# Second-layer weight transposes: PSUM bank assignment and the order of work around them on ScalarE, VectorE and TensorE

A Trainium2 kernel in raw Bass, reviewed for correctness before it was run.

## The reference

~~~python
import numpy as np
import jax
import jax.numpy as jnp
def _softmax(x, axis=-1):
    return jax.nn.softmax(x, axis=axis)
def _gelu(x):
    return jax.nn.gelu(x, approximate=True)
def _silu(x):
    return jax.nn.silu(x)
def _sigmoid(x):
    return jax.nn.sigmoid(x)
def _layernorm(x, axis=-1, eps=1e-05):
    m = jnp.mean(x, axis=axis, keepdims=True)
    v = jnp.var(x, axis=axis, keepdims=True)
    return (x - m) / jnp.sqrt(v + eps)
def _scatter_add(tgt, idx, src, axis=0):
    return tgt.at[idx].add(src)
def _segment_sum(src, seg, n):
    return jax.ops.segment_sum(src, seg, n)
kernel_name = 'mk_gnn_preln_d2_gnn_r32_da72ae'
def setup_inputs(seed: int=0):
    np.random.seed(seed)
    _w = jnp.asarray
    def _rec_inputs():
        import jax
        import jax.numpy as jnp
        _gk = jax.random.key(seed)
        x = -0.0002928 + 1 * jax.random.normal(jax.random.fold_in(_gk, 1), (256, 512), jnp.float32)
        src = jax.random.randint(jax.random.fold_in(_gk, 2), (8192,), 0, 256, jnp.int32)
        dst = jax.random.randint(jax.random.fold_in(_gk, 3), (8192,), 0, 256, jnp.int32)
        _o = jnp.argsort(dst, stable=True)
        src = src[_o]
        dst = dst[_o]
        return (x, src, dst)
    x, src, dst = _rec_inputs()
    def _L0_gnn_setup():
        import jax, jax.numpy as jnp
        import numpy as np
        N = 256
        D = 512
        E = 8192
        STEPS = 3
        key = jax.random.key(seed)
        k1, k2, k3 = jax.random.split(key, 3)
        x = jax.random.normal(k1, (N, D), dtype=jnp.float32)
        edge_index = jax.random.randint(k2, (2, E), 0, N, dtype=jnp.int32)
        W = jax.random.normal(k3, (D, D), dtype=jnp.float32) / np.sqrt(D)
        b = jnp.zeros((D,), dtype=jnp.float32)
        diffusion_weights = jnp.ones((STEPS + 1,), dtype=jnp.float32) / (STEPS + 1)
        return {'x': x, 'edge_index': edge_index, 'W': W, 'b': b, 'diffusion_weights': diffusion_weights}
    _L0_gnn_all = _L0_gnn_setup()
    _L0_gnn_in = {k: v for k, v in _L0_gnn_all.items() if k in ('W', 'b', 'diffusion_weights')}
    del _L0_gnn_all
    def _L1_gnn_setup():
        import jax, jax.numpy as jnp
        import numpy as np
        NUM_NODES = 256
        NUM_EDGES = 8192
        IN_C = 512
        OUT_C = 512
        key = jax.random.key(seed)
        k1, k2, k3, k4 = jax.random.split(key, 4)
        x = jax.random.normal(k1, (NUM_NODES, IN_C), dtype=jnp.float32)
        edge_index = jax.random.randint(k2, (2, NUM_EDGES), 0, NUM_NODES, dtype=jnp.int64)
        W = jax.random.normal(k3, (OUT_C, IN_C), dtype=jnp.float32) * (1.0 / np.sqrt(IN_C))
        b = jax.random.normal(k4, (OUT_C,), dtype=jnp.float32) * 0.01
        return {'x': x, 'edge_index': edge_index, 'W': W, 'b': b}
    _L1_gnn_all = _L1_gnn_setup()
    _L1_gnn_in = {k: v for k, v in _L1_gnn_all.items() if k in ('W', 'b')}
    del _L1_gnn_all
    return {'x': x, 'src': src, 'dst': dst, 'L0_gnn_W': _L0_gnn_in['W'], 'L0_gnn_b': _L0_gnn_in['b'], 'L0_gnn_diffusion_weights': _L0_gnn_in['diffusion_weights'], 'L1_gnn_W': _L1_gnn_in['W'], 'L1_gnn_b': _L1_gnn_in['b']}
def reference(x, src, dst, L0_gnn_W, L0_gnn_b, L0_gnn_diffusion_weights, L1_gnn_W, L1_gnn_b):
    import jax
    import jax.numpy as jnp
    def _L0_gnn_ref(x, edge_index, W, b, diffusion_weights):
        import jax, jax.numpy as jnp
        import numpy as np
        N = 256
        D = 512
        E = 8192
        STEPS = 3
        h = x @ W + b
        row, col = (edge_index[0], edge_index[1])
        adj = jnp.zeros((N, N), dtype=h.dtype)
        adj = adj.at[row, col].set(1.0)
        adj = adj.at[col, row].set(1.0)
        adj = adj + jnp.eye(N, dtype=h.dtype)
        row_sum = adj.sum(axis=1, keepdims=True)
        adj = adj / jnp.maximum(row_sum, 1.0)
        out = diffusion_weights[0] * h
        cur = h
        for i in range(STEPS):
            cur = adj @ cur
            out = out + diffusion_weights[i + 1] * cur
        return jax.nn.relu(out)
    def _L1_gnn_ref(x, edge_index, W, b):
        import jax, jax.numpy as jnp
        import numpy as np
        NUM_NODES = 256
        NUM_EDGES = 8192
        IN_C = 512
        OUT_C = 512
        n = x.shape[0]
        loop = jnp.arange(n, dtype=edge_index.dtype)
        rows = jnp.concatenate([edge_index[0], loop])
        cols = jnp.concatenate([edge_index[1], loop])
        adj = jnp.zeros((n, n), dtype=jnp.float32).at[rows, cols].set(1.0)
        deg = adj.sum(axis=1)
        deg_inv_sqrt = jnp.where(deg > 0, jax.lax.rsqrt(jnp.maximum(deg, 1e-30)), 0.0)
        norm = deg_inv_sqrt[:, None] * adj * deg_inv_sqrt[None, :]
        h = x @ W.T + b
        return norm @ h
    edge_index = jnp.stack([src, dst])
    h = jnp.maximum(_layernorm(x, axis=-1), 0.0)
    x = x + _L0_gnn_ref(h, edge_index, L0_gnn_W, L0_gnn_b, L0_gnn_diffusion_weights)
    h = jnp.maximum(_layernorm(x, axis=-1), 0.0)
    x = x + _L1_gnn_ref(h, edge_index, L1_gnn_W, L1_gnn_b)
    return x
_drawn_inputs = setup_inputs
def setup_inputs(seed=0):
    import zlib
    import numpy as np
    out = dict(_drawn_inputs(seed))
    spreads = {'L0_gnn_b': (0.0, 0.1), 'L0_gnn_diffusion_weights': (0.25, 0.6)}
    factors = {'L1_gnn_b': 6.683}
    for name, (base, spread) in spreads.items():
        noise = np.random.default_rng([zlib.crc32(name.encode()), seed]).standard_normal(out[name].shape)
        drawn = base * np.exp(spread * noise) if base else spread * noise
        out[name] = jnp.asarray(drawn.astype(out[name].dtype))
    for name, factor in factors.items():
        out[name] = (out[name] * factor).astype(out[name].dtype)
    return out
~~~

## The kernel before

This version passed the check below.

~~~python
from contextlib import ExitStack
import concourse.bass as bass
from concourse import mybir
F32 = mybir.dt.float32
BF16 = mybir.dt.bfloat16
FP16 = mybir.dt.float16
FP8 = mybir.dt.float8e5
I32 = mybir.dt.int32
U16 = mybir.dt.uint16
ALU = mybir.AluOpType
ACT = mybir.ActivationFunctionType
P = 128
EPS = 1e-5
def gnn_kernel(nc: bass.Bass, x, src, dst, w0, b0, dw, w1, b1, out):
    N, D = x.shape
    E = src.shape[0]
    NB = N // P
    DB = D // P
    CH = E // P
    BATCH = 8
    NBATCH = CH // BATCH
    GROUP_OF = [0, 0, 0, 1, 1, 1, 2, 2]
    NG = GROUP_OF[-1] + 1
    FOLD = 4096.0
    ONE8, FOLD8 = 60.0, 108.0
    ROUND = 1.5 * 2.0 ** 23 * FOLD
    assert NB == 2 and len(GROUP_OF) == NBATCH
    assert max(GROUP_OF.count(g) for g in range(NG)) * BATCH * P < FOLD
    assert GROUP_OF.count(NG - 1) * BATCH * P <= FOLD / 2
    HALF = D // 2
    WARMUP = 36
    SCALE = 256.0
    SA, SB = 8, 16
    TA, TB = 8, 8
    with ExitStack() as ctx:
        def sb(name, shape, dt):
            return ctx.enter_context(nc.sbuf_tensor(name, shape, dt))
        def sem(name):
            return ctx.enter_context(nc.semaphore(name))
        bank = [ctx.enter_context(nc.psum_tensor(f"bank{i}", [P, 512], F32)) for i in range(8)]
        count_ps = [bank[0], bank[1], bank[0]]
        h0T_ps = [bank[2], bank[3]]
        h_ps = [bank[4], bank[5]]
        sym_ps = [bank[6], bank[7]]
        m2_ps = [bank[6], bank[7]]
        m3_ps = [bank[0], bank[1]]
        small_ps = bank[7]
        z0_ps = bank[6]
        z1_ps = [bank[0], bank[1]]
        w1T_ps = [bank[2], bank[3], bank[2], bank[1]]
        g_ps = [bank[4], bank[5], bank[6], bank[7]]
        PIECES = [(0, slice(0, D // 2), bank[0]), (0, slice(D // 2, D), bank[3]), (1, slice(0, D // 2), bank[4]),
                  (1, slice(D // 2, D - P), bank[5]), (1, slice(D - P, D), bank[6])]
        idx = sb("idx", [P, 2, CH], I32)
        x_sb = sb("x_sb", [P, NB, D], F32)
        w0_sb = sb("w0_sb", [P, DB, D], F32)
        w1_sb = sb("w1_sb", [P, DB, D], F32)
        b0_row = sb("b0_row", [P, D], F32)
        b1_row = sb("b1_row", [P, D], F32)
        dw_sb = sb("dw_sb", [P, 4], F32)
        iota_lo = sb("iota_lo", [P, SB], U16)
        iota_hi = sb("iota_hi", [P, SA, 2], U16)
        ident = sb("ident", [P, P], F32)
        ident_bf = sb("ident_bf", [P, P], BF16)
        eye = sb("eye", [P, NB, N], BF16)
        ones = sb("ones", [P, 1], BF16)
        eps = sb("eps", [P, 1], F32)
        field = sb("field", [P, 4, CH, 2], U16)
        parity = sb("parity", [P, 2, CH, 2], U16)
        upper = sb("upper", [P, CH, 2], BF16)
        byte_s = sb("byte_s", [P, CH, 2], BF16)
        shift_d = sb("shift_d", [P, CH, 2], BF16)
        byte_d = sb("byte_d", [P, CH, 2], BF16)
        hi_s = sb("hi_s", [P, CH, SA, 2], BF16)
        lo_s = sb("lo_s", [P, CH, SB], BF16)
        lov_s = sb("lov_s", [P, CH, SB], BF16)
        hi_d = sb("hi_d", [P, CH, TA, 2], BF16)
        lo_d = sb("lo_d", [P, CH, TB], BF16)
        lov_d = sb("lov_d", [P, CH, TB], BF16)
        hot_s = sb("hot_s", [P, CH, N // 2], U16)
        hot_d = sb("hot_d", [P, CH, P // 2], U16)
        rounded = sb("rounded", [P, NG, N], F32)
        low = sb("low", [P, N], BF16)
        flags = sb("flags", [P, NG - 1, NB, N], BF16)
        prior = flags[:, NG - 2]
        own = sb("own", [P, NB, N], BF16)
        prior_eye = sb("prior_eye", [P, NB, N], BF16)
        total = sb("total", [P, NB, N], BF16)
        absent = sb("absent", [P, NB, N], BF16)
        loop = sb("loop", [P, NB, N], BF16)
        adj = sb("adj", [P, NB, N], BF16)
        rowsum = sb("rowsum", [P, NB], F32)
        deg256 = sb("deg256", [P, NB], F32)
        e256 = sb("e256", [P, NB], F32)
        e_hi = sb("e_hi", [P, NB], FP16)
        e_lo = sb("e_lo", [P, NB], F32)
        einv = sb("einv", [P, NB], F32)
        ea = sb("ea", [P, 2, NB, N], FP16)
        em = sb("em", [P, 2, NB, N], FP16)
        w0deg = sb("w0deg", [P, NB], F32)
        dws = sb("dws", [P, 2], F32)
        diag_w0 = sb("diag_w0", [P, NB, P], F32)
        adj_w1 = sb("adj_w1", [P, NB, N], F32)
        poly_b = sb("poly_b", [P, NB, N], F32)
        poly = sb("poly", [P, NB, N], F32)
        deg = sb("deg", [P, NB], F32)
        droot = sb("droot", [P, NB], F32)
        dinv = sb("dinv", [P, NB], F32)
        dpart = sb("dpart", [P, 3, NB], BF16)
        drest = sb("drest", [P, 2, NB], F32)
        rowsq = sb("rowsq", [P, NB], F32)
        dscale = sb("dscale", [P, NB], F32)
        dscaled = sb("dscaled", [P, NB], F32)
        dbias = sb("dbias", [P, NB], F32)
        igain = sb("igain", [P, NB], F32)
        dout = sb("dout", [P, NB], F32)
        beta = sb("beta", [P, NB], F32)
        scratch = sb("scratch", [P, 5, D], F32)
        negmean = sb("negmean", [P, 2, NB], F32)
        sumsq = sb("sumsq", [P, 2, NB], F32)
        std = sb("std", [P, NB], F32)
        rstd = sb("rstd", [P, NB], F32)
        usum = sb("usum", [P, 1], F32)
        stat1_sb = sb("stat1_sb", [P, 2, 6], F32)
        mv = sb("mv", [P, 2], F32)
        gain = sb("gain", [P, NB], F32)
        h0 = sb("h0", [P, NB, D], F32)
        h0T = sb("h0T", [P, NB, DB, P], F32)
        w1T = sb("w1T", [P, DB, D], F32)
        hw = sb("hw", [P, NB, D], F32)
        xd = sb("xd", [P, NB, D], F32)
        u = sb("u", [P, NB, D], F32)
        centred = sb("centred", [P, NB, D], F32)
        h1 = sb("h1", [P, 2, NB, D], FP16)
        gT = sb("gT", [P, DB, N], F32)
        x1 = sb("x1", [P, NB, D], F32)
        rest = sb("rest", [P, NB, D], F32)
        o_sb = sb("o_sb", [P, NB, D], F32)
        src_in, dst_in, dw_in, b0_in, b1_in = (sem(n) for n in ("src_in", "dst_in", "dw_in", "b0_in", "b1_in"))
        x_in = [sem(f"x_in{m}") for m in range(NB)]
        w0_in = [sem(f"w0_in{k}") for k in range(3)]
        w1_in = sem("w1_in")
        iota_ok, ident_ok, eye_ok, const_ok = (sem(n) for n in ("iota_ok", "ident_ok", "eye_ok", "const_ok"))
        zero_ok, identb_ok = sem("zero_ok"), sem("identb_ok")
        own_low, own_high = sem("own_low"), sem("own_high")
        fields_ok, bytes_ok, halves_ok, lov_ok = (sem(n) for n in ("fields_ok", "bytes_ok", "halves_ok", "lov_ok"))
        parity_ok, act_bytes = sem("parity_ok"), sem("act_bytes")
        hot_ok = sem("hot_ok")
        counted, rounded_ok, decoded, low_ok = (sem(n) for n in ("counted", "rounded_ok", "decoded", "low_ok"))
        negmean0, sumsq0, std0, rstd0, h0_ok = (sem(n) for n in ("negmean0", "sumsq0", "std0", "rstd0", "h0_ok"))
        h0T_done, h0T_ok, w1T_done, w1T_act, w1T_dve = (
            sem(n) for n in ("h0T_done", "h0T_ok", "w1T_done", "w1T_act", "w1T_dve"))
        hw_done, hw_ok = sem("hw_done"), sem("hw_ok")
        sym_done, adj_ok, deg256_ok, e256_ok, ehi_ok, elo_ok = (
            sem(n) for n in ("sym_done", "adj_ok", "deg256_ok", "e256_ok", "ehi_ok", "elo_ok"))
        eahi_act = sem("eahi_act")
        prior_eye_ok, total_ok, absent_ok, loop_ok = (
            sem(n) for n in ("prior_eye_ok", "total_ok", "absent_ok", "loop_ok"))
        eahi_ok, ealo_ok, einv_ok, m2_done, emhi_ok, emlo_ok, m3_done = (
            sem(n) for n in ("eahi_ok", "ealo_ok", "einv_ok", "m2_done", "emhi_ok", "emlo_ok", "m3_done"))
        diag_ok, adjw_ok, polya_ok, polyb_ok, poly_ok, w0deg_ok, dws_ok, xd_ok = (
            sem(n) for n in ("diag_ok", "adjw_ok", "polya_ok", "polyb_ok", "poly_ok", "w0deg_ok", "dws_ok", "xd_ok"))
        deg_done, deg_ok, droot_ok, dinv_ok, dpart_ok, beta_done, beta_ok, dscale_ok, rowsq_ok, dbias_ok, dout_ok = (
            sem(n) for n in ("deg_done", "deg_ok", "droot_ok", "dinv_ok", "dpart_ok", "beta_done", "beta_ok",
                             "dscale_ok", "rowsq_ok", "dbias_ok", "dout_ok"))
        z_done, u_ok, negmean1, sumsq1, stat1, mv1, igain_ok, gain_ok = (
            sem(n) for n in ("z_done", "u_ok", "negmean1", "sumsq1", "stat1", "mv1", "igain_ok", "gain_ok"))
        centred_act, centred_dve = sem("centred_act"), sem("centred_dve")
        h1hi_ok, h1lo_ok, g_done, gT_act, gT_dve = (sem(n) for n in ("h1hi_ok", "h1lo_ok", "g_done", "gT_act", "gT_dve"))
        x1_ok, rest_ok, o_done, o_ok, stored = (sem(n) for n in ("x1_ok", "rest_ok", "o_done", "o_ok", "stored"))
        block = ctx.enter_context(nc.Block())
        @block.sync
        def _(sp):
            sp.dma_start(idx[:, 0, :], src.rearrange("(p c) -> p c", p=P)).then_inc(src_in, 16)
            for m in range(NB):
                sp.dma_start(x_sb[:, m, :], x[m * P:(m + 1) * P, :]).then_inc(x_in[m], 16)
            w0_v = w0.rearrange("(k p) n -> p k n", p=P)
            for i, blocks in enumerate((slice(0, 1), slice(1, 2), slice(2, DB))):
                sp.dma_start(w0_sb[:, blocks], w0_v[:, blocks]).then_inc(w0_in[i], 16)
            sp.dma_start(b0_row[:], b0.rearrange("(a d) -> a d", a=1).broadcast_to([P, D])).then_inc(b0_in, 16)
            sp.dma_start(w1_sb[:], w1.rearrange("(k p) n -> p k n", p=P)).then_inc(w1_in, 16)
            sp.dma_start(b1_row[:], b1.rearrange("(a d) -> a d", a=1).broadcast_to([P, D])).then_inc(b1_in, 16)
            for i, (m, cols, _) in enumerate(PIECES):
                sp.wait_ge(o_ok, i + 1)
                sp.dma_start(out[m * P:(m + 1) * P, cols], o_sb[:, m, cols]).then_inc(stored, 16)
            sp.wait_ge(stored, 16 * len(PIECES))
        @block.gpsimd
        def _(pool):
            pool.memset(ident_bf[:], 0.0).then_inc(zero_ok, 1)
            pool.wait_ge(zero_ok, 1)
            pool.affine_select(ident_bf[:], ident_bf[:], pattern=[[1, P]], compare_op=ALU.not_equal, fill=1.0,
                               base=0, channel_multiplier=-1).then_inc(identb_ok, 1)
            pool.iota(iota_lo[:], [[1, SB]], base=0, channel_multiplier=0,
                      allow_small_or_imprecise_dtypes=True).then_inc(iota_ok, 1)
            pool.iota(iota_hi[:], [[1, SA], [0, 2]], base=0, channel_multiplier=0,
                      allow_small_or_imprecise_dtypes=True).then_inc(iota_ok, 1)
            pool.memset(ident[:], 0.0).then_inc(zero_ok, 1)
            pool.memset(eye[:], 0.0).then_inc(zero_ok, 1)
            pool.memset(ones[:], 1.0).then_inc(const_ok, 1)
            pool.memset(eps[:], EPS).then_inc(const_ok, 1)
            pool.wait_ge(zero_ok, 3)
            pool.affine_select(ident[:], ident[:], pattern=[[1, P]], compare_op=ALU.not_equal, fill=1.0,
                               base=0, channel_multiplier=-1).then_inc(ident_ok, 1)
            pool.affine_select(eye[:], eye[:], pattern=[[-P, NB], [1, N]], compare_op=ALU.not_equal, fill=1.0,
                               base=0, channel_multiplier=-1).then_inc(eye_ok, 1)
            pool.wait_ge(eye_ok, 1)
            pool.wait_ge(decoded, NG - 1)
            pool.tensor_tensor(prior_eye[:], prior, eye[:], ALU.add).then_inc(prior_eye_ok, 1)
            pool.wait_ge(prior_eye_ok, 1)
            pool.wait_ge(own_low, 1)
            pool.wait_ge(own_high, 1)
            pool.tensor_tensor(total[:], own[:], prior_eye[:], ALU.add).then_inc(total_ok, 1)
            for m in range(NB):
                pool.wait_ge(adjw_ok, m + 1)
                pool.wait_ge(diag_ok, m + 1)
                own_cols = adj_w1[:, m, m * P:(m + 1) * P]
                pool.tensor_tensor(own_cols, own_cols, diag_w0[:, m], ALU.add).then_inc(polya_ok, 1)
            pool.tensor_tensor(rowsq[:], rowsum[:], rowsum[:], ALU.mult).then_inc(rowsq_ok, 1)
            pool.wait_ge(deg_ok, 1)
            pool.tensor_scalar(dscale[:], deg[:], SCALE ** -2, None, ALU.mult).then_inc(dscale_ok, 1)
            pool.wait_ge(rowsq_ok, 1)
            pool.wait_ge(dscale_ok, 1)
            pool.tensor_scalar(dscaled[:], dscale[:], 1.0 / D, None, ALU.mult)
            pool.tensor_tensor(dbias[:], rowsq[:], dscale[:], ALU.mult).then_inc(dbias_ok, 1)
            pool.wait_ge(dbias_ok, 1)
            pool.tensor_scalar(dbias[:], dbias[:], EPS, None, ALU.mult).then_inc(dbias_ok, 1)
            pool.wait_ge(dinv_ok, 1)
            pool.tensor_copy(dpart[:, 0], dinv[:]).then_inc(dpart_ok, 1)
            pool.tensor_scalar(dout[:], dinv[:], 1.0 / SCALE, None, ALU.mult).then_inc(dout_ok, 1)
            pool.wait_ge(dpart_ok, 1)
            pool.tensor_tensor(drest[:, 0], dinv[:], dpart[:, 0], ALU.subtract).then_inc(dpart_ok, 1)
            pool.wait_ge(dpart_ok, 2)
            pool.tensor_copy(dpart[:, 1], drest[:, 0]).then_inc(dpart_ok, 1)
            pool.wait_ge(dpart_ok, 3)
            pool.tensor_tensor(dpart[:, 2], drest[:, 0], dpart[:, 1], ALU.subtract).then_inc(dpart_ok, 1)
        @block.scalar
        def _(act):
            act.dma_start(idx[:, 1, :], dst.rearrange("(p c) -> p c", p=P)).then_inc(dst_in, 16)
            act.dma_start(dw_sb[:], dw.rearrange("(a d) -> a d", a=1).broadcast_to([P, 4])).then_inc(dw_in, 16)
            act.preload_act_table(ACT.Sqrt)
            act.wait_ge(parity_ok, 1)
            act.activation(shift_d[:], parity[:, 1], ACT.Copy, scale=255.0, bias=1.0).then_inc(act_bytes, 1)
            act.activation(byte_s[:], parity[:, 0], ACT.Copy, scale=255.0 * ONE8, bias=ONE8).then_inc(act_bytes, 1)
            def centre0(m):
                act.wait_ge(x_in[m], 16)
                act.activation(scratch[:, m], x_sb[:, m], ACT.Copy, scale=-1.0 / D,
                               accum_out=negmean[:, 0, m:m + 1]).then_inc(negmean0, 1)
                act.wait_ge(negmean0, m + 1)
                for c in range(2):
                    half = slice(c * HALF, (c + 1) * HALF)
                    act.activation(h0[:, m, half], x_sb[:, m, half], ACT.Relu,
                                   bias=negmean[:, 0, m:m + 1]).then_inc(h0_ok, 1)
            def deviation0(m):
                act.activation(scratch[:, NB + m], x_sb[:, m], ACT.Square, bias=negmean[:, 0, m:m + 1],
                               accum_out=sumsq[:, 0, m:m + 1]).then_inc(sumsq0, 1)
            def take_h0(m):
                for c in range(2):
                    act.wait_ge(h0T_done, 2 * m + c + 1)
                    act.activation(h0T[:, m, 2 * c:2 * c + 2].rearrange("p k n -> p (k n)"), h0T_ps[c][:, 0:2 * P],
                                   ACT.Copy).then_inc(h0T_ok, 1)
            centre0(0)
            take_h0(0)
            centre0(1)
            for m in range(NB):
                deviation0(m)
            act.wait_ge(sumsq0, NB)
            act.wait_ge(const_ok, 2)
            act.activation(std[:], sumsq[:, 0], ACT.Sqrt, scale=1.0 / D, bias=eps[:, 0:1]).then_inc(std0, 1)
            take_h0(1)
            def take_w1(k):
                act.wait_ge(w1T_done, k + 1)
                act.activation(w1T[:, k], w1T_ps[k][:, :], ACT.Copy).then_inc(w1T_act, 1)
            for g in range(NG - 1):
                act.wait_ge(counted, g + 1)
                act.activation(rounded[:, g], count_ps[g][:, 0:N], ACT.Copy, bias=ROUND).then_inc(rounded_ok, 1)
            act.wait_ge(rounded_ok, NG)
            act.activation(own[:, 1], rounded[:, NG - 1], ACT.Copy, bias=-ROUND).then_inc(own_high, 1)
            act.wait_ge(dw_in, 16)
            act.wait_ge(adj_ok, 1)
            act.activation(adj_w1[:, 0], adj[:, 0], ACT.Copy, scale=dw_sb[:, 1:2]).then_inc(adjw_ok, 1)
            act.wait_ge(adj_ok, NB)
            act.activation(w0deg[:], rowsum[:], ACT.Copy, scale=dw_sb[:, 0:1]).then_inc(w0deg_ok, 1)
            act.wait_ge(e256_ok, 1)
            act.activation(ea[:, 0, 1], adj[:, 1], ACT.Copy, scale=e256[:, 1:2]).then_inc(eahi_act, 1)
            act.activation(adj_w1[:, 1], adj[:, 1], ACT.Copy, scale=dw_sb[:, 1:2]).then_inc(adjw_ok, 1)
            def diagonal(m):
                act.activation(diag_w0[:, m], eye[:, m, m * P:(m + 1) * P], ACT.Copy,
                               scale=w0deg[:, m:m + 1]).then_inc(diag_ok, 1)
            act.wait_ge(eye_ok, 1)
            act.wait_ge(w0deg_ok, 1)
            diagonal(0)
            for m in range(NB):
                act.wait_ge(m2_done, m + 1)
                act.wait_ge(einv_ok, 1)
                act.activation(em[:, 0, m], m2_ps[m][:, 0:N], ACT.Copy, scale=einv[:, m:m + 1]).then_inc(emhi_ok, 1)
            diagonal(1)
            act.wait_ge(total_ok, 1)
            act.activation(absent[:], total[:], ACT.Relu, scale=-1.0, bias=1.0).then_inc(absent_ok, 1)
            act.wait_ge(absent_ok, 1)
            act.activation(loop[:], absent[:], ACT.Copy, scale=-1.0, bias=1.0).then_inc(loop_ok, 1)
            act.wait_ge(deg_ok, 1)
            act.activation(droot[:], deg[:], ACT.Sqrt).then_inc(droot_ok, 1)
            for m in range(NB):
                act.activation(xd[:, m], x_sb[:, m], ACT.Copy, scale=rowsum[:, m:m + 1]).then_inc(xd_ok, 1)
            take_w1(0)
            def value(m, c):
                half = slice(c * HALF, (c + 1) * HALF)
                act.wait_ge(gain_ok, m + 1)
                if (m, c) == (0, 1):
                    act.wait_ge(centred_act, 1)
                else:
                    act.wait_ge(centred_dve, m + c + 1)
                act.activation(h1[:, 0, m, half], centred[:, m, half], ACT.Copy,
                               scale=gain[:, m:m + 1]).then_inc(h1hi_ok, 1)
            act.wait_ge(u_ok, 1)
            act.activation(negmean[:, 1, 0:1], usum[:], ACT.Copy, scale=-1.0 / D).then_inc(negmean1, 1)
            act.wait_ge(negmean1, 1)
            act.activation(scratch[:, 2 * NB], u[:, 0], ACT.Square, bias=negmean[:, 1, 0:1],
                           accum_out=sumsq[:, 1, 0:1]).then_inc(sumsq1, 1)
            act.wait_ge(dbias_ok, 2)
            act.wait_ge(sumsq1, 1)
            act.activation(igain[:, 0:1], sumsq[:, 1, 0:1], ACT.Sqrt, scale=dscaled[:, 0:1],
                           bias=dbias[:, 0:1]).then_inc(igain_ok, 1)
            act.activation(centred[:, 0, HALF:D], u[:, 0, HALF:D], ACT.Relu,
                           bias=negmean[:, 1, 0:1]).then_inc(centred_act, 1)
            value(0, 0)
            act.wait_ge(mv1, 1)
            act.activation(igain[:, 1:2], mv[:, 1:2], ACT.Sqrt, scale=dscale[:, 1:2],
                           bias=dbias[:, 1:2]).then_inc(igain_ok, 1)
            value(0, 1)
            value(1, 0)
            value(1, 1)
            def take_g(c):
                act.wait_ge(g_done, c + 1)
                act.activation(gT[:, c], g_ps[c][:, 0:N], ACT.Copy).then_inc(gT_act, 1)
            take_w1(1)
            take_g(0)
            take_w1(2)
            take_g(2)
            for m in range(NB):
                act.activation(x1[:, m], u[:, m], ACT.Copy, scale=einv[:, m:m + 1]).then_inc(x1_ok, 1)
        @block.vector
        def _(dve):
            halves = idx[:].bitcast(U16).rearrange("p s (c t) -> p s c t", t=2)
            def low_half(s):
                return halves[:, s, :, 0:1].broadcast_to([P, CH, 2])
            def field_of(f, s, shift_by, mask):
                return dve.tensor_scalar(field[:, f], low_half(s), shift_by, mask,
                                         ALU.logical_shift_right, ALU.bitwise_and)
            def paired(ap, n):
                return ap.rearrange("p c (a t) -> p c a t", a=1).broadcast_to([P, CH, n, 2])
            def shared(ap, n):
                return ap.rearrange("p (c n) t -> p c n t", c=1).broadcast_to([P, CH, n, 2])
            def in_pairs(ap):
                return ap.rearrange("p c (n t) -> p c n t", t=2)
            dve.wait_ge(src_in, 16)
            dve.tensor_scalar(parity[:, 0], low_half(0), 1, None, ALU.bitwise_and)
            field_of(0, 0, 5, SA - 1)
            field_of(1, 0, 1, SB - 1)
            dve.wait_ge(dst_in, 16)
            dve.tensor_scalar(parity[:, 1], low_half(1), 1, None, ALU.bitwise_and).then_inc(parity_ok, 1)
            field_of(2, 1, 4, TA - 1)
            field_of(3, 1, 1, TB - 1)
            dve.tensor_scalar(upper[:], low_half(1), float(P), FOLD8 - ONE8, ALU.is_ge, ALU.mult).then_inc(fields_ok, 1)
            dve.wait_ge(fields_ok, 1)
            dve.wait_ge(iota_ok, 2)
            lo_table = iota_lo[:].rearrange("p (n t) -> p n t", t=2)
            dve.tensor_tensor(in_pairs(lo_d[:]), shared(lo_table[:, 0:TB // 2], TB // 2),
                              paired(field[:, 3], TB // 2), ALU.is_equal)
            dve.tensor_tensor(in_pairs(lo_s[:]), shared(lo_table, SB // 2),
                              paired(field[:, 1], SB // 2), ALU.is_equal).then_inc(halves_ok, 1)
            dve.wait_ge(act_bytes, 1)
            dve.scalar_tensor_tensor(byte_d[:], upper[:], ONE8, shift_d[:], ALU.add, ALU.mult).then_inc(bytes_ok, 1)
            dve.tensor_tensor(hi_d[:], shared(iota_hi[:], TA), paired(field[:, 2], TA), ALU.is_equal)
            dve.tensor_tensor(hi_s[:], shared(iota_hi[:], SA), paired(field[:, 0], SA), ALU.is_equal)
            dve.wait_ge(halves_ok, 1)
            dve.wait_ge(bytes_ok, 1)
            dve.tensor_tensor(in_pairs(lov_d[:]), in_pairs(lo_d[:]), paired(byte_d[:], TB // 2), ALU.mult)
            dve.wait_ge(act_bytes, 2)
            dve.tensor_tensor(in_pairs(lov_s[:]), in_pairs(lo_s[:]), paired(byte_s[:], SB // 2),
                              ALU.mult).then_inc(lov_ok, 1)
            def expand(hot, hi, lov, na, nb, b):
                c = slice(b * BATCH, (b + 1) * BATCH)
                o = hot[:, c].rearrange("p c (a n t) -> p c a n t", a=na, t=2)
                i0 = hi[:, c].rearrange("p c a (n t) -> p c a n t", n=1).broadcast_to([P, BATCH, na, nb // 2, 2])
                i1 = lov[:, c].rearrange("p c (a n t) -> p c a n t", a=1, t=2).broadcast_to([P, BATCH, na, nb // 2, 2])
                return dve.tensor_tensor(o, i0, i1, ALU.mult)
            def batch(b):
                expand(hot_d, hi_d, lov_d, TA, TB, b)
                expand(hot_s, hi_s, lov_s, SA, SB, b).then_inc(hot_ok, 1)
            def decode(g):
                dve.wait_ge(rounded_ok, g + 1)
                v = count_ps[g][:, 0:N]
                if g == 0:
                    dve.tensor_scalar(flags[:, g, 1], v, FOLD, None, ALU.is_ge)
                    dve.scalar_tensor_tensor(flags[:, g, 0], rounded[:, g], ROUND, v, ALU.subtract,
                                             ALU.not_equal).then_inc(decoded, 1)
                    return
                dve.wait_ge(decoded, g)
                dve.scalar_tensor_tensor(low[:], rounded[:, g], ROUND, v, ALU.subtract,
                                         ALU.not_equal).then_inc(low_ok, 1)
                dve.scalar_tensor_tensor(flags[:, g, 1], v, FOLD, flags[:, g - 1, 1], ALU.is_ge, ALU.max)
                dve.wait_ge(low_ok, g)
                dve.tensor_tensor(flags[:, g, 0], low[:], flags[:, g - 1, 0], ALU.max).then_inc(decoded, 1)
            def take_hw(m):
                dve.wait_ge(b0_in, 16)
                dve.wait_ge(rstd0, 1)
                dve.wait_ge(hw_done, m + 1)
                dve.scalar_tensor_tensor(hw[:, m], h_ps[m][:, :], rstd[:, m:m + 1], b0_row[:], ALU.mult,
                                         ALU.add).then_inc(hw_ok, 1)
            dve.wait_ge(lov_ok, 1)
            for b in range(6):
                batch(b)
            decode(0)
            for b in range(6, NBATCH):
                batch(b)
            decode(1)
            v = count_ps[NG - 1][:, 0:N]
            dve.wait_ge(counted, NG)
            dve.tensor_scalar(rounded[:, NG - 1], v, ROUND, None, ALU.add).then_inc(rounded_ok, 1)
            dve.wait_ge(rounded_ok, NG)
            dve.scalar_tensor_tensor(own[:, 0], rounded[:, NG - 1], ROUND, v, ALU.subtract,
                                     ALU.not_equal).then_inc(own_low, 1)
            dve.wait_ge(std0, 1)
            dve.reciprocal(rstd[:], std[:]).then_inc(rstd0, 1)
            dve.wait_ge(eye_ok, 1)
            for m in range(NB):
                dve.wait_ge(sym_done, m + 1)
                dve.scalar_tensor_tensor(adj[:, m], sym_ps[m][:, 0:N], 1.0, eye[:, m], ALU.min, ALU.add,
                                         accum_out=rowsum[:, m:m + 1]).then_inc(adj_ok, 1)
            dve.wait_ge(adj_ok, NB)
            dve.tensor_scalar(deg256[:], rowsum[:], 1.0, 1.0 / SCALE, ALU.max, ALU.mult).then_inc(deg256_ok, 1)
            dve.wait_ge(deg256_ok, 1)
            dve.reciprocal(e256[:], deg256[:]).then_inc(e256_ok, 1)
            dve.wait_ge(e256_ok, 1)
            dve.tensor_copy(e_hi[:], e256[:]).then_inc(ehi_ok, 1)
            dve.tensor_scalar(ea[:, 0, 0], adj[:, 0], e256[:, 0:1], None, ALU.mult).then_inc(eahi_ok, 1)
            dve.wait_ge(ehi_ok, 1)
            dve.tensor_tensor(e_lo[:], e256[:], e_hi[:], ALU.subtract).then_inc(elo_ok, 1)
            dve.wait_ge(elo_ok, 1)
            for m in range(NB):
                dve.tensor_scalar(ea[:, 1, m], adj[:, m], e_lo[:, m:m + 1], None, ALU.mult).then_inc(ealo_ok, 1)
            dve.tensor_scalar(einv[:], e256[:], 1.0 / SCALE, None, ALU.mult).then_inc(einv_ok, 1)
            dve.wait_ge(dw_in, 16)
            dve.tensor_scalar(dws[:], dw_sb[:, 2:4], 1.0 / SCALE, None, ALU.mult).then_inc(dws_ok, 1)
            take_hw(0)
            for m in range(NB):
                dve.wait_ge(emhi_ok, m + 1)
                dve.wait_ge(einv_ok, 1)
                dve.scalar_tensor_tensor(em[:, 1, m], m2_ps[m][:, 0:N], einv[:, m:m + 1], em[:, 0, m], ALU.mult,
                                         ALU.subtract).then_inc(emlo_ok, 1)
            dve.wait_ge(dws_ok, 1)
            for m in range(NB):
                dve.wait_ge(polya_ok, m + 1)
                dve.scalar_tensor_tensor(poly_b[:, m], m2_ps[m][:, 0:N], dws[:, 0:1], adj_w1[:, m], ALU.mult,
                                         ALU.add).then_inc(polyb_ok, 1)
            for m in range(NB):
                dve.wait_ge(m3_done, m + 1)
                dve.wait_ge(polyb_ok, m + 1)
                dve.scalar_tensor_tensor(poly[:, m], m3_ps[m][:, 0:N], dws[:, 1:2], poly_b[:, m], ALU.mult,
                                         ALU.add).then_inc(poly_ok, 1)
            dve.wait_ge(deg_done, 1)
            dve.tensor_scalar(deg[:], small_ps[:, 0:NB], 1e-30, None, ALU.max).then_inc(deg_ok, 1)
            take_hw(1)
            dve.wait_ge(droot_ok, 1)
            dve.reciprocal(dinv[:], droot[:]).then_inc(dinv_ok, 1)
            def norm_gain1(m):
                dve.wait_ge(igain_ok, m + 1)
                dve.reciprocal(gain[:, m:m + 1], igain[:, m:m + 1]).then_inc(gain_ok, 1)
            def centre(c):
                cols = slice(c * HALF, (c + 1) * HALF)
                dve.wait_ge(mv1, 1)
                dve.tensor_scalar(centred[:, 1, cols], u[:, 1, cols], mv[:, 0:1], 0.0, ALU.subtract,
                                  ALU.max).then_inc(centred_dve, 1)
            def remainder(m, c):
                cols = slice(c * HALF, (c + 1) * HALF)
                dve.wait_ge(gain_ok, m + 1)
                if (m, c) == (0, 1):
                    dve.wait_ge(centred_act, 1)
                else:
                    dve.wait_ge(centred_dve, m + c + 1)
                dve.wait_ge(h1hi_ok, 2 * m + c + 1)
                dve.scalar_tensor_tensor(h1[:, 1, m, cols], centred[:, m, cols], gain[:, m:m + 1], h1[:, 0, m, cols],
                                         ALU.mult, ALU.subtract).then_inc(h1lo_ok, 1)
            dve.wait_ge(z_done, 1)
            dve.wait_ge(xd_ok, 1)
            dve.scalar_tensor_tensor(u[:, 0], z0_ps[:, :], 0.0, xd[:, 0], ALU.max, ALU.add,
                                     accum_out=usum[:]).then_inc(u_ok, 1)
            dve.wait_ge(xd_ok, 2)
            def join(c):
                cols = slice(c * HALF, (c + 1) * HALF)
                dve.wait_ge(z_done, c + 2)
                dve.scalar_tensor_tensor(u[:, 1, cols], z1_ps[c][:, 0:HALF], 0.0, xd[:, 1, cols], ALU.max,
                                         ALU.add).then_inc(u_ok, 1)
            def stats(c):
                cols = slice(c * HALF, (c + 1) * HALF)
                dve.wait_ge(u_ok, c + 2)
                dve.bn_stats(stat1_sb[:, c], u[:, 1, cols]).then_inc(stat1, 1)
            join(0)
            dve.wait_ge(negmean1, 1)
            dve.tensor_scalar(centred[:, 0, 0:HALF], u[:, 0, 0:HALF], negmean[:, 1, 0:1], 0.0, ALU.add,
                              ALU.max).then_inc(centred_dve, 1)
            stats(0)
            join(1)
            norm_gain1(0)
            stats(1)
            dve.wait_ge(beta_done, 1)
            dve.tensor_tensor(beta[:], small_ps[:, 16:16 + NB], dinv[:], ALU.mult).then_inc(beta_ok, 1)
            dve.wait_ge(stat1, 2)
            dve.bn_aggr(mv[:], stat1_sb[:]).then_inc(mv1, 1)
            remainder(0, 0)
            centre(0)
            norm_gain1(1)
            centre(1)
            remainder(0, 1)
            remainder(1, 0)
            remainder(1, 1)
            for c in (1, 3):
                dve.wait_ge(g_done, c + 1)
                dve.tensor_copy(gT[:, c], g_ps[c][:, 0:N]).then_inc(gT_dve, 1)
            dve.wait_ge(w1T_done, 4)
            dve.tensor_copy(w1T[:, 3], w1T_ps[3][:, :]).then_inc(w1T_dve, 1)
            dve.wait_ge(b1_in, 16)
            dve.wait_ge(beta_ok, 1)
            dve.wait_ge(dout_ok, 1)
            for m in range(NB):
                dve.wait_ge(x1_ok, m + 1)
                dve.scalar_tensor_tensor(rest[:, m], b1_row[:], beta[:, m:m + 1], x1[:, m], ALU.mult,
                                         ALU.add).then_inc(rest_ok, 1)
            for i, (m, cols, ps) in enumerate(PIECES):
                dve.wait_ge(rest_ok, m + 1)
                dve.wait_ge(o_done, i + 1)
                dve.scalar_tensor_tensor(o_sb[:, m, cols], ps[:, 0:cols.stop - cols.start], dout[:, m:m + 1],
                                         rest[:, m, cols], ALU.mult, ALU.add).then_inc(o_ok, 1)
        @block.tensor
        def _(pe):
            def cols(m):
                return slice(m * P, (m + 1) * P)
            hot_s8 = hot_s[:].bitcast(FP8)
            hot_d8 = hot_d[:].bitcast(FP8)
            pe.wait_ge(identb_ok, 1)
            for _ in range(WARMUP):
                pe.matmul(sym_ps[0][:, 0:P], ident_bf[:], ident_bf[:], start=True, stop=True)
            def turn_h0(m):
                for c in range(2):
                    pe.wait_ge(h0_ok, 2 * m + c + 1)
                    if m > 0:
                        pe.wait_ge(h0T_ok, 2 * (m - 1) + c + 1)
                    for k in range(2):
                        last = pe.transpose(h0T_ps[c][:, cols(k)], h0[:, m, cols(2 * c + k)], ident[:])
                    last.then_inc(h0T_done, 1)
            def turn_w1(k):
                pe.wait_ge(w1_in, 16)
                if k < 2:
                    pe.wait_ge(h0T_ok, 2 + k + 1)
                elif k == 2:
                    pe.wait_ge(w1T_act, 1)
                else:
                    pe.wait_ge(u_ok, 3)
                for o in range(DB):
                    last = pe.transpose(w1T_ps[k][:, cols(o)], w1_sb[:, o, cols(k)], ident[:])
                last.then_inc(w1T_done, 1)
            def times_w0(m, k, columns=(slice(0, D),)):
                if k % 2 == 0:
                    pe.wait_ge(h0T_ok, 2 * m + k // 2 + 1)
                pe.wait_ge(w0_in[min(k, 2)], 16)
                for n in columns:
                    mm = pe.matmul(h_ps[m][:, n], h0T[:, m, k], w0_sb[:, k, n], start=(k == 0), stop=(k == DB - 1))
                if k == DB - 1:
                    mm.then_inc(hw_done, 1)
            def count(b):
                g = GROUP_OF[b]
                first, final = b == GROUP_OF.index(g), b == NBATCH - 1 - GROUP_OF[::-1].index(g)
                pe.wait_ge(hot_ok, b + 1)
                if first and g >= 2:
                    pe.wait_ge(decoded, g - 1)
                for c in range(b * BATCH, (b + 1) * BATCH):
                    mm = pe.matmul(count_ps[g][:, 0:N], hot_d8[:, c, :], hot_s8[:, c, :],
                                   start=(first and c == b * BATCH), stop=(final and c == (b + 1) * BATCH - 1))
                if final:
                    mm.then_inc(counted, 1)
            pe.wait_ge(ident_ok, 1)
            turn_h0(0)
            times_w0(0, 0)
            times_w0(0, 1)
            count(0)
            turn_h0(1)
            count(1)
            count(2)
            for b in range(3, 6):
                count(b)
            times_w0(0, 2, (slice(0, HALF),))
            for b in range(6, NBATCH):
                count(b)
            def add_both(m, of, first, final):
                pe.matmul(sym_ps[m][:, 0:N], ident_bf[:], of[:, m], start=first, stop=False)
                for k in range(NB):
                    last = pe.matmul(sym_ps[m][:, cols(k)], of[:, k, cols(m)], ident_bf[:],
                                     start=False, stop=(final and k == NB - 1))
                return last
            pe.wait_ge(decoded, NG - 1)
            for m in range(NB):
                add_both(m, prior, True, False)
            times_w0(0, 2, (slice(HALF, D),))
            pe.wait_ge(own_low, 1)
            pe.wait_ge(own_high, 1)
            for m in range(NB):
                add_both(m, own[:], False, True).then_inc(sym_done, 1)
            times_w0(0, 3)
            times_w0(1, 0)
            pe.wait_ge(adj_ok, NB)
            for m in range(NB):
                for part, ready in ((0, eahi_ok), (1, ealo_ok)):
                    for k in range(NB):
                        if part == 0 and k == 1:
                            pe.wait_ge(eahi_act, 1)
                        else:
                            pe.wait_ge(ready, k + 1)
                        mm = pe.matmul(m2_ps[m][:, 0:N], adj[:, k, cols(m)], ea[:, part, k],
                                       start=(part == 0 and k == 0), stop=(part == 1 and k == NB - 1))
                mm.then_inc(m2_done, 1)
            times_w0(1, 1)
            for m in range(NB):
                for k in range(NB):
                    pe.wait_ge(emhi_ok, k + 1)
                    pe.matmul(m3_ps[m][:, 0:N], adj[:, k, cols(m)], em[:, 0, k], start=(k == 0), stop=False)
                    pe.wait_ge(emlo_ok, k + 1)
                    mm = pe.matmul(m3_ps[m][:, 0:N], adj[:, k, cols(m)], em[:, 1, k], start=False, stop=(k == NB - 1))
                mm.then_inc(m3_done, 1)
            times_w0(1, 2)
            times_w0(1, 3)
            pe.wait_ge(loop_ok, 1)
            pe.wait_ge(const_ok, 1)
            pe.wait_ge(polyb_ok, NB)
            for m in range(NB):
                for k in range(NB):
                    mm = pe.matmul(small_ps[:, m:m + 1], loop[:, k, cols(m)], ones[:], start=(k == 0), stop=(k == NB - 1))
            mm.then_inc(deg_done, 1)
            turn_w1(0)
            for k in range(NB):
                pe.wait_ge(poly_ok, k + 1)
                pe.wait_ge(hw_ok, k + 1)
                mm = pe.matmul(z0_ps[:, :], poly[:, k, cols(0)], hw[:, k], start=(k == 0), stop=(k == NB - 1))
            mm.then_inc(z_done, 1)
            for c in range(2):
                for k in range(NB):
                    mm = pe.matmul(z1_ps[c][:, 0:HALF], poly[:, k, cols(1)], hw[:, k, c * HALF:(c + 1) * HALF],
                                   start=(k == 0), stop=(k == NB - 1))
                mm.then_inc(z_done, 1)
            turn_w1(1)
            pe.wait_ge(dpart_ok, 4)
            for m in range(NB):
                for t in range(3):
                    for k in range(NB):
                        mm = pe.matmul(small_ps[:, 16 + m:17 + m], loop[:, k, cols(m)], dpart[:, t, k:k + 1],
                                       start=(t == 0 and k == 0), stop=(t == 2 and k == NB - 1))
            mm.then_inc(beta_done, 1)
            turn_w1(2)
            turn_w1(3)
            def gather(k):
                for c in range(DB):
                    for part, ready in ((0, h1hi_ok), (1, h1lo_ok)):
                        if c % 2 == 0:
                            pe.wait_ge(ready, 2 * k + c // 2 + 1)
                        mm = pe.matmul(g_ps[c][:, 0:N], h1[:, part, k, cols(c)], loop[:, k],
                                       start=(k == 0 and part == 0), stop=(k == NB - 1 and part == 1))
                    if k == NB - 1:
                        mm.then_inc(g_done, 1)
            pe.wait_ge(beta_ok, 1)
            gather(0)
            gather(1)
            def times_w1(i, k):
                m, n, ps = PIECES[i]
                mm = pe.matmul(ps[:, 0:n.stop - n.start], gT[:, k, cols(m)], w1T[:, k, n],
                               start=(k == 0), stop=(k == DB - 1))
                if k == DB - 1:
                    mm.then_inc(o_done, 1)
            for k in range(DB):
                pe.wait_ge((gT_act, gT_dve)[k % 2], k // 2 + 1)
                if k < 3:
                    pe.wait_ge(w1T_act, k + 1)
                else:
                    pe.wait_ge(w1T_dve, 1)
                for i in range(2):
                    times_w1(i, k)
            for i in range(2, len(PIECES)):
                for k in range(DB):
                    times_w1(i, k)
_INS = ["x", "src", "dst", "L0_gnn_W", "L0_gnn_b", "L0_gnn_diffusion_weights", "L1_gnn_W", "L1_gnn_b"]
def kernel(**inputs):
    import numpy as _np
    import concourse.bacc as _bacc
    from concourse import mybir as _mybir
    from concourse.bass_utils import run_bass_kernel_spmd as _run
    nc = _bacc.Bacc("TRN2", target_bir_lowering=False, num_devices=1)
    arrays, args = {}, []
    for name in _INS:
        a = _np.ascontiguousarray(inputs[name])
        arrays[f"in_{name}_dram"] = a
        args.append(nc.dram_tensor(f"in_{name}_dram", a.shape, _mybir.dt.from_np(a.dtype), kind="ExternalInput").ap())
    out = nc.dram_tensor("out_0_dram", arrays["in_x_dram"].shape, _mybir.dt.float32, kind="ExternalOutput").ap()
    gnn_kernel(nc, *args, out)
    r = _run(nc, [arrays], core_ids=[0])
    return r.results[0]["out_0_dram"]
~~~

## The change

The change takes the transposes of `w1` off the critical path of the second layer norm. Each of the four blocks gets its own bank (2, 3, 0, 1), so block 2 no longer waits for block 0 to be evacuated, and the first output piece moves to bank 2. `turn_w1(0)` now follows the `z` matmuls. ScalarE evacuates the first transpose only after the four `value` calls, and VectorE centres both halves of row block 1 before its first remainder.

~~~diff
--- before.py
+++ after.py
@@ -46,11 +46,11 @@
         m3_ps = [bank[0], bank[1]]
         small_ps = bank[7]
         z0_ps = bank[6]
         z1_ps = [bank[0], bank[1]]
-        w1T_ps = [bank[2], bank[3], bank[2], bank[1]]
+        w1T_ps = [bank[2], bank[3], bank[0], bank[1]]
         g_ps = [bank[4], bank[5], bank[6], bank[7]]
-        PIECES = [(0, slice(0, D // 2), bank[0]), (0, slice(D // 2, D), bank[3]), (1, slice(0, D // 2), bank[4]),
+        PIECES = [(0, slice(0, D // 2), bank[2]), (0, slice(D // 2, D), bank[3]), (1, slice(0, D // 2), bank[4]),
                   (1, slice(D // 2, D - P), bank[5]), (1, slice(D - P, D), bank[6])]
         idx = sb("idx", [P, 2, CH], I32)
         x_sb = sb("x_sb", [P, NB, D], F32)
         w0_sb = sb("w0_sb", [P, DB, D], F32)
@@ -301,9 +301,8 @@
             act.wait_ge(deg_ok, 1)
             act.activation(droot[:], deg[:], ACT.Sqrt).then_inc(droot_ok, 1)
             for m in range(NB):
                 act.activation(xd[:, m], x_sb[:, m], ACT.Copy, scale=rowsum[:, m:m + 1]).then_inc(xd_ok, 1)
-            take_w1(0)
             def value(m, c):
                 half = slice(c * HALF, (c + 1) * HALF)
                 act.wait_ge(gain_ok, m + 1)
                 if (m, c) == (0, 1):
@@ -332,10 +331,11 @@
             value(1, 1)
             def take_g(c):
                 act.wait_ge(g_done, c + 1)
                 act.activation(gT[:, c], g_ps[c][:, 0:N], ACT.Copy).then_inc(gT_act, 1)
+            take_w1(0)
+            take_g(0)
             take_w1(1)
-            take_g(0)
             take_w1(2)
             take_g(2)
             for m in range(NB):
                 act.activation(x1[:, m], u[:, m], ACT.Copy, scale=einv[:, m:m + 1]).then_inc(x1_ok, 1)
@@ -507,12 +507,12 @@
             dve.wait_ge(beta_done, 1)
             dve.tensor_tensor(beta[:], small_ps[:, 16:16 + NB], dinv[:], ALU.mult).then_inc(beta_ok, 1)
             dve.wait_ge(stat1, 2)
             dve.bn_aggr(mv[:], stat1_sb[:]).then_inc(mv1, 1)
+            centre(0)
+            centre(1)
+            norm_gain1(1)
             remainder(0, 0)
-            centre(0)
-            norm_gain1(1)
-            centre(1)
             remainder(0, 1)
             remainder(1, 0)
             remainder(1, 1)
             for c in (1, 3):
@@ -552,12 +552,10 @@
             def turn_w1(k):
                 pe.wait_ge(w1_in, 16)
                 if k < 2:
                     pe.wait_ge(h0T_ok, 2 + k + 1)
-                elif k == 2:
-                    pe.wait_ge(w1T_act, 1)
                 else:
-                    pe.wait_ge(u_ok, 3)
+                    pe.wait_ge(u_ok, k)
                 for o in range(DB):
                     last = pe.transpose(w1T_ps[k][:, cols(o)], w1_sb[:, o, cols(k)], ident[:])
                 last.then_inc(w1T_done, 1)
             def times_w0(m, k, columns=(slice(0, D),)):
@@ -635,9 +633,8 @@
             for m in range(NB):
                 for k in range(NB):
                     mm = pe.matmul(small_ps[:, m:m + 1], loop[:, k, cols(m)], ones[:], start=(k == 0), stop=(k == NB - 1))
             mm.then_inc(deg_done, 1)
-            turn_w1(0)
             for k in range(NB):
                 pe.wait_ge(poly_ok, k + 1)
                 pe.wait_ge(hw_ok, k + 1)
                 mm = pe.matmul(z0_ps[:, :], poly[:, k, cols(0)], hw[:, k], start=(k == 0), stop=(k == NB - 1))
@@ -646,8 +643,9 @@
                 for k in range(NB):
                     mm = pe.matmul(z1_ps[c][:, 0:HALF], poly[:, k, cols(1)], hw[:, k, c * HALF:(c + 1) * HALF],
                                    start=(k == 0), stop=(k == NB - 1))
                 mm.then_inc(z_done, 1)
+            turn_w1(0)
             turn_w1(1)
             pe.wait_ge(dpart_ok, 4)
             for m in range(NB):
                 for t in range(3):
~~~

## The check

The check is the build for the chip, then a run in the instruction-level simulator with its race detector on. The run must end, and the outputs must be finite and agree with the reference within bounds. The ways it can end:

A. it passes
B. a data race: two accesses to the same memory (SBUF, PSUM or DRAM) that nothing orders, a PSUM bank conflict among them
C. a semaphore race: a wait that different increments can meet, or an increment or clear that is not ordered with a wait and can change what the wait sees
D. deadlock or hang: instructions wait on each other for ever, whether the build finds the cycle, the simulator stops, or the run times out
E. NaN or inf turns up in an output or on the way
F. wrong values: finite, but they differ from the reference by more than the check allows
G. a read of memory that was never written or still holds another tile's data, or an access out of bounds
H. the build refuses the kernel: no space, an operand or instruction that the hardware rules do not allow, or a check of the builder such as low-precision accumulation
I. the chip stops the program with an error

## The review, before the run

**Bank 3, the place that deserves the least trust.** `w1T_ps[1]` is `bank[3]`, and so is the bank of `PIECES[1]`.
- Reader: ScalarE's `take_w1(1)` reads all 512 columns of bank 3 and then raises `w1T_act` to 2.
- Next writer: `times_w1(1, 0)` on TensorE writes columns 0:256 of bank 3 with `start=True`.

Before `times_w1(1, 0)`, the final loop at k = 0 waits only for `gT_act` ≥ 1 and `w1T_act` ≥ 1. The wait for `w1T_act` ≥ 2 comes at k = 1, after that write has been issued.

In the old ScalarE order, `take_w1(1)` stood before `take_g(0)`. So `gT_act` ≥ 1 implied that bank 3 had been read, although no wait named it.

The new order is `take_w1(0)`, `take_g(0)`, `take_w1(1)`. Now `gT_act` = 1 and `w1T_act` = 1 are both reached before `take_w1(1)` starts. No other wait on TensorE covers it: `beta_ok`, `h1hi_ok`, `h1lo_ok` and `gT_act` = 1 all come from earlier work or from another engine.

The evacuation of w1 block 1 and the first matmul of output piece 1 are therefore unordered. Columns 0:256 hold the transposes for o = 0 and 1, so the matmul could overwrite them before they reach `w1T[:, 1]`. The Trainium skill's PSUM page also counts a TensorE write beside a ScalarE read of one bank and quadrant as a collision, to be guarded by semaphore per bank. A lucky schedule may keep the values right, because the rest of `gather(1)` and `times_w1(0, 0)` delay the write. That is timing, not order.

**Other banks**
- Bank 2: `turn_w1(0)` waits for `h0T_ok` ≥ 3, the last read of `h0T_ps[0]`. `PIECES[0]` then writes it after `w1T_act` ≥ 1, which is `take_w1(0)`. Safe.
- Bank 3, first reuse: `turn_w1(1)` waits for `h0T_ok` ≥ 4. Safe.
- Bank 0: `turn_w1(2)` waits for `u_ok` ≥ 2. The increments are `u[:, 0]` = 1, `join(0)` = 2, `join(1)` = 3, and `join(0)` is the reader of `z1_ps[0]`. `m3_ps[0]` was covered by `poly_ok`. Safe.
- Bank 1: `turn_w1(3)` waits for `u_ok` ≥ 3, after `join(1)`. Safe.
- Banks 4 to 7: `hw_ok` = 2, `u_ok` ≥ 3 and `beta_ok` order the `g_ps` writes. `gT_act` 1 and 2 and `gT_dve` 1 order output pieces 2 to 4. Safe.

**Semaphore counts**
- `w1T_done` rises 1 to 4 in transpose order. ScalarE waits for 1, 2, 3 and VectorE for 4.
- `w1T_act` reaches 3 and TensorE waits for 1, 2, 3. The totals match; the fault is which value guards which bank.
- `centred_dve` is 1 for row 0 half 0, then 2 and 3 from `centre(0)` and `centre(1)`. `value` and `remainder` wait for 1, 2, 3 as before.
- Each of these semaphores is raised only by compute instructions of a single engine, so there is no semaphore race.

**Deadlock**
- `norm_gain1(1)` now precedes `remainder(0, 0)` and waits for `igain_ok` ≥ 2. ScalarE reaches that through `value(0, 0)`, which needs `gain_ok` 1 and `centred_dve` 1, and through `mv1`. None of these needs a remainder, so there is no cycle.
- `beta_done` needs `turn_w1(0)` and `turn_w1(1)`, which wait only for loaded weights and `h0T_ok`.
- `take_w1(0)` after `value(1, 1)` blocks nothing upstream, because no transpose waits for `w1T_act` any more.

**Shapes, dtypes, numerics.** Operands and sizes are unchanged. Each output piece opens with `start=True` in a bank with no other open group. Every `w1T` block is written before its matmul reads it. Arithmetic is the same apart from what the bank 3 overlap could corrupt.

Chances: A 4%, B 91%, C 1%, D 1%, E 0.5%, F 1.5%, G 0.5%, H 0.25%, I 0.25%.

Forecast: B

## The result

The version failed with a data race.

~~~text
PsumBankConflict: PSUM bank conflict (core 0): PE WRITE(bank3) and the earlier Activation READ(bank3) both use PSUM bank 3, partitions 0-31, and nothing orders them: the earlier instruction is Activation instruction #45 and engine PE is only synchronized with Activation instructions through #44. Two engines may not access one 2048-byte PSUM bank within the same 32-partition quadrant at the same time, reads included and whether or not their bytes overlap (here partitions 0-127 on Activation and 0-127 on PE): the bank is one single-ported RAM per partition and the hardware does not arbitrate. On trn2 the NEFF runs to completion and NRT reports TRAINIUM_NC_ERROR_TYPE_PSUM_COLLISION (NRT_EXEC_COMPLETED_WITH_ERR, code 1004), a colliding read can return corrupted data and a colliding Activation or DVE write is mostly dropped; measured for every pairing of a PE write, an Activation read or write and a DVE read or write in one block, clean across quadrants and across banks. Order the two with a semaphore wait, or put them on different banks. (neuron-cc's scheduler fences such pairs, in a pass concourse does not run; Tile serializes the accesses to each PSUM bank.)
Prior Instruction I-213 : ACT Activation wait:S[w1T_done]>=2 out=[dt.float32@w1T_set+512:[[2048, 128], [1, 512]]] in=[dt.float32@bank3_set:[[512, 128], [1, 512]], 0, 1, 0] func=ActivationFunctionType.Copy  update:S[w1T_act]++1
Current Instruction I-675 :  PE Matmult out=[dt.float32@bank3_set:[[512, 128], [1, 256]]] in=[dt.float32@w1T_set+256:[[2048, 128], [1, 256]], dt.float32@gT_set:[[1024, 128], [1, 128]]] start_tensor_calc=True stop_tensor_calc=False tile_size=(128, 128) tile_position=(0, 0) 
~~~

## The repair

A later version passed the same check. Against the failing version:

~~~diff
--- before.py
+++ after.py
@@ -634,18 +634,19 @@
                 for k in range(NB):
                     mm = pe.matmul(small_ps[:, m:m + 1], loop[:, k, cols(m)], ones[:], start=(k == 0), stop=(k == NB - 1))
             mm.then_inc(deg_done, 1)
-            for k in range(NB):
+            def diffuse(part, k):
+                m, n, ps = [(0, slice(0, D), z0_ps), (1, slice(0, HALF), z1_ps[0]), (1, slice(HALF, D), z1_ps[1])][part]
                 pe.wait_ge(poly_ok, k + 1)
                 pe.wait_ge(hw_ok, k + 1)
-                mm = pe.matmul(z0_ps[:, :], poly[:, k, cols(0)], hw[:, k], start=(k == 0), stop=(k == NB - 1))
-            mm.then_inc(z_done, 1)
-            for c in range(2):
-                for k in range(NB):
-                    mm = pe.matmul(z1_ps[c][:, 0:HALF], poly[:, k, cols(1)], hw[:, k, c * HALF:(c + 1) * HALF],
-                                   start=(k == 0), stop=(k == NB - 1))
-                mm.then_inc(z_done, 1)
-            turn_w1(0)
-            turn_w1(1)
+                mm = pe.matmul(ps[:, 0:n.stop - n.start], poly[:, k, cols(m)], hw[:, k, n], start=(k == 0), stop=(k == NB - 1))
+                if k == NB - 1:
+                    mm.then_inc(z_done, 1)
+            diffuse(0, 0)
+            diffuse(1, 0)
+            diffuse(0, 1)
+            diffuse(1, 1)
+            diffuse(2, 0)
+            diffuse(2, 1)
             pe.wait_ge(dpart_ok, 4)
             for m in range(NB):
                 for t in range(3):
@@ -653,6 +654,8 @@
                         mm = pe.matmul(small_ps[:, 16 + m:17 + m], loop[:, k, cols(m)], dpart[:, t, k:k + 1],
                                        start=(t == 0 and k == 0), stop=(t == 2 and k == NB - 1))
             mm.then_inc(beta_done, 1)
+            turn_w1(0)
+            turn_w1(1)
             turn_w1(2)
             turn_w1(3)
             def gather(k):
@@ -680,6 +683,8 @@
                 else:
                     pe.wait_ge(w1T_dve, 1)
                 for i in range(2):
+                    if (k, i) == (0, 1):
+                        pe.wait_ge(w1T_act, 2)
                     times_w1(i, k)
             for i in range(2, len(PIECES)):
                 for k in range(DB):
~~~

## Which parts matter

Each of these was run through the same check:

- only the part of the repair at lines 637 to 648 (from `for k in range(NB):`) of the failing version: read memory that it had not written, or went out of bounds ("RuntimeError: Attempt to read data for psum tensor bank2 (id: 3) accessed memory that's partially uninitialized")
- only the part of the repair at lines 656 to 656 (from `turn_w1(2)`) of the failing version: failed with a data race ("PsumBankConflict: PSUM bank conflict (core 0): Activation READ(bank2) and the earlier PE WRITE(bank2) both use PSUM bank 2, partitions 0-31, and nothing orders them: the earlier instruction is PE instruction #179 and engine Activation is only synchronized with PE instructions through #175. Two engines may not access one 2048-byte PSUM bank within the same 32-partition quadrant at the same time, reads included and whether or not their bytes overlap (here partitions 0-127 on PE and 0-127 on Activation): the bank is one single-ported RAM per partition and t")
- only the part of the repair at lines 683 to 683 (from `times_w1(i, k)`) of the failing version: passed the check

## Why

**The fault.** Bank 3 has two uses late in the kernel: `w1T_ps[1]` and the output of `PIECES[1]`.

- ScalarE's `take_w1(1)` reads all 512 columns of it into `w1T[:, 1]`, then raises `w1T_act` to 2.
- TensorE's `times_w1(1, 0)` writes columns 0:256 of it, with `start=(k == 0)`.

Ahead of that write, the final loop at k = 0 waits for `(gT_act, gT_dve)[k % 2], k // 2 + 1`, which is `gT_act` ≥ 1, and for `w1T_act, k + 1`, which is `w1T_act` ≥ 1. The wait for `w1T_act` ≥ 2 belongs to k = 1, after the write.

The version before had the same two waits. It was safe because its ScalarE order was `take_w1(1)`, `take_g(0)`, so `gT_act` = 1 implied that bank 3 had been read. The change reorders this to `take_w1(0)`, `take_g(0)`, `take_w1(1)`. Both k = 0 waits can now be met before `take_w1(1)` has run.

**The message.** The prior instruction waits `S[w1T_done]>=2`, writes `w1T_set+512`, which is `w1T[:, 1]`, and updates `S[w1T_act]++1`. It is `take_w1(1)`. The current one reads `w1T_set+256` (block 0, columns 256:512) and `gT_set`, and writes 256 columns of bank 3 with `start_tensor_calc=True`. It is `times_w1(1, 0)`. TensorE "is only synchronized with Activation instructions through #44", while the read is #45. In ScalarE code order the activation just before `take_w1(1)` is `take_g(0)`, the one behind `gT_act` = 1.

**What removes it.** The added lines `if (k, i) == (0, 1):` and `pe.wait_ge(w1T_act, 2)` stand directly before the conflicting write. This part alone passed the check. It is a cure: the semaphore counts completion of the very read that was unordered. No cycle arises: `take_w1(1)` waits for `w1T_done` ≥ 2, which `turn_w1(1)` raises earlier in TensorE's own order, and ScalarE reaches it right after `take_g(0)`, which TensorE has already waited for.

**What does not.** The other two parts reschedule the diffusion matmuls and move the first two transposes behind the `beta` matmuls. Neither names bank 3's reader. They belong together:

- The first alone deletes `turn_w1(0)` and `turn_w1(1)`. Then `turn_w1(2)` satisfies `w1T_done` ≥ 1, and `take_w1(0)` reads all of bank 2, where only columns 0:256 were ever written, by the `h0` transposes. That fits the "partially uninitialized" message.
- The second alone runs both transposes twice. The first pass meets the `w1T_done` wait, and the second pass writes bank 2 with nothing ordering it against `take_w1(0)`.

Those two failures come from splitting the pair. The pair without the new wait was not run. By the code it would still lack the order.

**Not settled.** The run stopped at the conflict, so whether the output values would have been wrong is not shown.

## On a chip

It can do harm: the Trainium skill's PSUM page records that a TensorE write beside a ScalarE read of one bank and quadrant raises a collision (status 1004) and mostly gives the reader wrong data. By the code, a matmul that ran early could also overwrite transposed weights before they are copied. No hardware run of this kernel is shown, so how often the two would overlap is open.

## The review in hindsight

The review forecast B and named the exact pair. The deciding step was to evaluate the final loop's waits at k = 0, giving `gT_act` ≥ 1 and `w1T_act` ≥ 1, and to compare them with both ScalarE orders: "So `gT_act` ≥ 1 implied that bank 3 had been read, although no wait named it." It also went bank by bank and closed the others, and the later run with one added wait bears that out.

One remark needs a limit: "the rest of `gather(1)` and `times_w1(0, 0)` delay the write." `gather(1)` comes before the `gT_act` wait and can run while `take_g(0)` is still copying. After that wait, apart from the `w1T_act` ≥ 1 wait already met, only `times_w1(0, 0)` stands before the write, while ScalarE goes straight from `take_g(0)` to `take_w1(1)`. The part of `gather(1)` that overlaps that copy therefore gives `take_w1(1)` no margin; how much margin is left is not shown. The forecast did not rest on it.

## What to carry to other kernels

When evacuations on one engine are reordered, list every wait elsewhere that held only because a later increment of that engine implied an earlier read. For each PSUM bank used again, find, for each engine that reads it, a wait whose value implies that this engine's last reader has completed, and check that it precedes the first new write, at the first loop trip and not a later one. Matching increment totals do not show this: here `w1T_act` reached 3 and was waited for up to 3, but the value guarding bank 3 came one trip too late.
